# A change to a kernel

A Trainium2 kernel in raw Bass. Each change is traced through the code before it is run; then its result is given, and at the end why.

## The inputs

From the reference program:

~~~python
kernel_name = 'mk_decoder_postln_d1_seqx_r4_299f48'
~~~

The reference program's inputs, by name, type and shape:

~~~text
x: float32 [8, 512, 256]
ctx_1024: float32 [8, 64, 256]
L0_attn_ln_g: float32 [256]
L0_attn_ln_b: float32 [256]
L0_attn_W_in: float32 [1024, 256]
L0_attn_conv_w: float32 [512, 4]
L0_attn_conv_b: float32 [512]
L0_attn_W_x: float32 [48, 512]
L0_attn_W_dt: float32 [512, 16]
L0_attn_dt_bias: float32 [512]
L0_attn_A_log: float32 [512, 16]
L0_attn_D: float32 [512]
L0_attn_W_out: float32 [256, 512]
L0_xattn_Wq: float32 [256, 256]
L0_xattn_Wk: float32 [256, 256]
L0_xattn_Wv: float32 [256, 256]
L0_xattn_gru_wih: float32 [768, 256]
L0_xattn_gru_whh: float32 [768, 256]
L0_xattn_gru_bih: float32 [768]
L0_xattn_gru_bhh: float32 [768]
L0_xattn_slot_norm_w: float32 [256]
L0_xattn_input_norm_w: float32 [256]
L0_ffn_W_fc: float32 [1024, 256]
L0_ffn_W_proj: float32 [256, 1024]
~~~

## The kernel

This version passes the check below. Parts that the changes do not touch are left out, as marked.

~~~python
from contextlib import ExitStack
import concourse.bass as bass
from concourse import mybir
F32 = mybir.dt.float32
BF16 = mybir.dt.bfloat16
ALU = mybir.AluOpType
ACT = mybir.ActivationFunctionType
AX = mybir.AxisListType
P = 128
BATCH, L, E = 8, 512, 256
DIN, NS, DTR, KC = 512, 16, 16, 4
M = 64
F = 4 * E
NI = 3
ET, DT, FT, TT = E // P, DIN // P, F // P, L // P
BC = 2 * NS
PAIRS = NS // 2
GROUPS = DT * PAIRS
LAG = 2
SCALE = float(E) ** -0.5
LN_EPS, RMS_EPS = 1e-5, 1e-6
BETA, THRESHOLD, STEPS = 0.9, 1.0, 5
HR = 3
COLS = {}
_at = 0
for _name, _n in (("conv_w", DT * KC), ("conv_b", DT), ("dt_bias", DT), ("A_log", DT * NS), ("D", DT),
                  ("bih", 6), ("bhh", 6), ("slot_w", ET), ("input_w", ET), ("ln_g", ET), ("ln_b", ET)):
    COLS[_name] = slice(_at, _at + _n)
# ... lines 29 to 35 stand in the diff
c_sq c_ve c_rs c_norm x_full pnT_ready g_ready vw_ready sq_ready lnss_done rsb_done sc_done mx_done nmx_done ex_done
rz_done an0_done lnv_done rt_done eps_done newton_done an_done trz_ready nh_ready v1_done v2_done n_ready d_done e_done h_done
xs_done x2_stat x2_aggr x2_ve x2_rs x2_norm x2T_ready
f_full f_relu f_sq fd_full y_copied spike out_res out_stat out_aggr out_ve out_rs out_norm
xin_load xres_load ctx_load out_store
""".split()
def decoder_layer(nc, x, ctx_in, cols_d, w_inT, w_xT, w_dtT, w_outT, wq_d, wk_d, wv_d, wihT, whhT, w_fcT, w_prT, out):
    with ExitStack() as ctx:
        def sb(name, shape, dt=F32):
            return ctx.enter_context(nc.sbuf_tensor(name, shape, dt))
        def ps(name, shape):
            return ctx.enter_context(nc.psum_tensor(name, shape, F32))
        w_in = sb("w_in", [P, ET, 2 * DIN])
# ... lines 49 to 61 left out
        ident = sb("ident", [P, P])
        ones = sb("ones", [P, M])
        mhalf = sb("mhalf", [P, TT])
        rms_eps = sb("rms_eps", [P, 1])
        sel32 = sb("sel32", [3 * BC, BC])
        sel = sb("sel", [3 * BC, BC], BF16)
        reg_a = sb("reg_a", [P, 2060 + HR * 1024])
# ... lines 69 to 75 stand in the diff
        bcr = reg_a[0:3 * BC, 0:L]
        dtin = reg_a[3 * BC:3 * BC + DTR, L:2 * L]
        xn = reg_y[:, 0:2, :].rearrange("p a (b e) -> p (a b) e", e=E)
        xnT = reg_y[:, 2:4, :]
        sp = reg_y
        yv = reg_y
        xin = sb("xin", [P, TT, E])
        xres = sb("xres", [P, TT, E])
        u2 = sb("u2", [P, DT, L])
        sz = sb("sz", [P, DT, L])
        dt = sb("dt", [P, DT, L])
        dtu = sb("dtu", [P, DT, L])
# ... lines 88 to 90 left out
        hT = sb("hT", [P, ET, L])
        x2 = sb("x2", [P, TT, E])
# ... lines 93 to 98 left out
        sc = sb("sc", [M, L])
        an = sb("an", [M, L])
        rt = sb("rt", [M, L])
        gT = sb("gT", [P, ET, M])
        pnT = sb("pnT", [P, ET, M])
        vw = sb("vw", [M, 3 * E])
# ... lines 105 to 111 stand in the diff
        px = ps("px", [P, 2, L])
        s = {n: ctx.enter_context(nc.semaphore(n)) for n in COUNTS}
        late_weights_in = ctx.enter_context(nc.semaphore("late_weights_in"))
        weights_in = ctx.enter_context(nc.semaphore("weights_in"))
        consts_done = ctx.enter_context(nc.semaphore("consts_done"))
        params_done = ctx.enter_context(nc.semaphore("params_done"))
        setup_full = ctx.enter_context(nc.semaphore("setup_full"))
        setup_copied = ctx.enter_context(nc.semaphore("setup_copied"))
# ... lines 120 to 123 left out
        def col(name, j):
            return cols[:, COLS[name].start + j:COLS[name].start + j + 1]
# ... lines 126 to 146 left out
            body(BATCH + 1, False, False, True)
        SLOTS = GROUPS + LAG + 1
        SPIKE_OPS = 2 + 3 * (STEPS - 1)
        plan = {}
# ... lines 151 to 177 stand in the diff
                    slot_step(*step)
        def chunk_end(g):
            c, r = divmod(g - LAG, PAIRS)
            return c - 1 if 1 <= c <= DT and r == 0 else None
        @block.sync
        def _(sp_):
            for dst, src in loads:
                sp_.dma_start(dst[:], src).then_inc(weights_in, 16)
            for dst, src in late_loads:
                sp_.dma_start(dst[:], src).then_inc(late_weights_in, 16)
            sp_.wait_ge(weights_in, 16 * len(loads))
            sp_.wait_ge(arrived, 4)
            sp_.sem_clear(range(s[COUNTS[0]].num, s[COUNTS[-1]].num + 1))
            sp_.sem_clear(arrived)
            sp_.sem_inc(go, 1)
            def body(i, mamba, slots, ffn):
# ... lines 194 to 200 stand in the diff
                    sp_.wait_ge(s["out_norm"], TT)
                    sp_.dma_start(tokens(out, i - 2), acc.rearrange("p (i e) -> p i e", e=E)).then_inc(s["out_store"], 16)
                    waits += ["out_store"]
                if mamba:
                    if slots:
                        sp_.wait_ge(s["pnT_ready"], 2)
                    sp_.dma_start(ctxt[:], ctx_in[bass.ds(i, 1)].rearrange("a m e -> (a m) e")).then_inc(s["ctx_load"], 16)
# ... lines 208 to 216 left out
        def _(pool):
            pool.memset(ones[:], 1.0).then_inc(consts_done, 1)
            pool.memset(mhalf[:], -0.5).then_inc(consts_done, 1)
            pool.memset(rms_eps[:], RMS_EPS).then_inc(consts_done, 1)
            pool.memset(ident[:], 0.0).then_inc(consts_done, 1)
            pool.wait_ge(consts_done, 4)
            pool.affine_select(out=ident[:], in_=ident[:], compare_op=ALU.not_equal, fill=1.0, base=0,
                               pattern=[[-1, P]], channel_multiplier=1).then_inc(consts_done, 1)
# ... lines 225 to 231 stand in the diff
                    pool.wait_ge(s["c_ve"], 1)
                    pool.tensor_tensor(small[:, 2:3], small[:, 1:2], mhalf[0:M, 0:1], ALU.pow).then_inc(s["c_rs"], 1)
                elif step == "cand":
                    pool.wait_ge(s["n_ready"], ET * (k + 1))
                    pool.tensor_tensor(nh, hT[:].rearrange("p a t -> p (a t)"), nn, ALU.subtract).then_inc(s["d_done"], 1)
                elif (step, k) == ("final", 1):
                    rstd("x2")
# ... lines 239 to 262 stand in the diff
                        q = g % PAIRS
                        pool.wait_ge(s["scan_done"], g + 1)
                        pool.wait_ge(s["cb_ready"], 2 * q + 2)
                        pool.tensor_tensor(h[:, g % HR], h[:, g % HR], cb[:, 2 * q:2 * q + 2], ALU.mult).then_inc(s["hc_done"], 1)
                    if mamba and chunk_end(g) is not None:
                        c = chunk_end(g)
                        pool.wait_ge(s["ypost_done"], c + 1)
                        pool.tensor_tensor(yv[:, c], yv[:, c], sz[:, c], ALU.mult).then_inc(s["yz_done"], 1)
# ... lines 271 to 276 left out
        def _(pe):
            def merge_weights():
                pe.wait_ge(late_weights_in, 16 * len(late_loads))
                for e1 in range(ET):
                    for d in range(ET):
                        mm = pe.matmul(px[:, e1, 0:E], wk[:, d, e1 * P:(e1 + 1) * P], wq[:, d, :], start=(d == 0), stop=(d == ET - 1))
                mm.then_inc(setup_full, 1)
                for e1 in range(ET):
                    pe.wait_ge(setup_copied, e1 + 1)
                    for j in range(2):
                        for d in range(ET):
# ... lines 288 to 294 stand in the diff
                    if k == 1:
                        pe.wait_ge(s["c_norm"], 1)
                        for e in range(ET):
                            mm = pe.transpose(px[:, 0, e * M:(e + 1) * M], ctxt[:, e * P:(e + 1) * P], ident[0:M, 0:M])
                        mm.then_inc(s["x_full"], 1)
                    if k == 2:
                        pe.wait_ge(s["pnT_ready"], 2)
                        for e in range(ET):
                            for d in range(ET):
                                mm = pe.matmul(px[:, 1, e * M:(e + 1) * M], mqk[:, d, e * P:(e + 1) * P], pnT[:, d],
                                               start=(d == 0), stop=(d == ET - 1))
                        mm.then_inc(s["x_full"], 1)
                    if k == 3:
                        for j in range(2):
                            if j == 1:
                                pe.wait_ge(s["g_ready"], 2)
                            for d in range(ET):
                                mm = pe.matmul(px[0:M, j, 0:384], pnT[:, d], wvih[:, d, j * 384:(j + 1) * 384],
                                               start=(d == 0), stop=(d == ET - 1))
                            mm.then_inc(s["x_full"], 1)
                    return
                f0 = 4 + 10 * k
                if step == "norm":
                    pe.wait_ge(s["vw_ready"], 2)
                    if k:
                        pe.wait_ge(s["h_done"], k)
# ... lines 321 to 346 stand in the diff
                    for e in range(ET):
                        mm = pe.matmul(px[:, b, :], whh[:, e, (4 + j) * P:(5 + j) * P], hT[:, e], start=(e == 0), stop=(e == ET - 1))
                    mm.then_inc(s["x_full"], 1)
                elif step == "cand_x":
                    b = (j + 1) % 2
                    pe.wait_ge(s["nh_ready"], ET * k + j + 1)
                    pe.matmul(px[:, b, :], vw[:, (4 + j) * P:(5 + j) * P], an[:], start=True, stop=True).then_inc(s["x_full"], 1)
                elif step == "up":
                    ffn_up(k)
                elif step == "final":
                    if k == 0:
                        pe.wait_ge(s["h_done"], NI)
                        pe.wait_ge(s["v2_done"], 2 * NI)
                        for i2 in range(TT):
                            for e in range(ET):
                                o = (i2 % 2) * E + e * P
                                mm = pe.transpose(px[:, i2 // 2, o:o + P], hT[:, e, i2 * P:(i2 + 1) * P], ident[:])
                        mm.then_inc(s["x_full"], 1)
                    if k == 2:
                        pe.wait_ge(s["x2_norm"], TT)
                        for e in range(ET):
# ... lines 368 to 383 stand in the diff
                for c in range(DT):
                    mm = pe.matmul(pb[0:3 * BC + DTR, 2, :], w_x[:, c], u2[:, c], start=(c == 0), stop=(c == DT - 1))
                mm.then_inc(s["pre_full"], 1)
            def dt_proj():
# ... lines 388 to 392 left out
            def z_proj(c):
                if c >= 2:
                    pe.wait_ge(s["sz_ready"], c - 1)
                bank = py if c % 2 else pc
                for e in range(ET):
                    mm = pe.matmul(bank[:], w_in[:, e, (DT + c) * P:(DT + c + 1) * P], xnT[:, e], start=(e == 0), stop=(e == ET - 1))
                mm.then_inc(s["z_full"], 1)
            def ffn_up(f):
                if f < 2:
                    pe.wait_ge(s["x2T_ready"], 2)
                else:
                    pe.wait_ge(s["f_relu"], f - 1)
                for e in range(ET):
                    mm = pe.matmul(px[:, f % 2, :], w_fc[:, e, f * P:(f + 1) * P], x2T[:, e], start=(e == 0), stop=(e == ET - 1))
                mm.then_inc(s["f_full"], 1)
            def out_proj(c):
                for i2 in range(TT):
                    mm = pe.matmul(pb[:, i2, 0:E], yv[:, c, i2 * P:(i2 + 1) * P], w_out[:, c], start=(c == 0), stop=(c == DT - 1))
                    if c == DT - 1:
                        mm.then_inc(s["op_full"], 1)
            def ffn_down(i2):
                if i2 == 0:
                    pe.wait_ge(s["f_sq"], FT)
                for f in range(FT):
                    mm = pe.matmul(px[:, i2 // 2, (i2 % 2) * E:(i2 % 2 + 1) * E], hid[:, f, i2 * P:(i2 + 1) * P], w_pr[:, f],
                                   start=(f == 0), stop=(f == FT - 1))
                mm.then_inc(s["fd_full"], 1)
# ... lines 420 to 426 stand in the diff
                for j in range(2):
                    mm = pe.matmul(pb[:, 2 * (g % 2) + j, :], sel[:, n + j:n + j + 1].to_broadcast([3 * BC, P]), bcs[:], start=True, stop=True)
                mm.then_inc(s["bcb_full"], 1)
            def cbm(n):
                if n:
                    pe.wait_ge(s["cb_ready"], n)
                else:
                    pe.wait_ge(s["sz_ready"], DT)
                pe.matmul(pc[:], sel[:, NS + n:NS + n + 1].to_broadcast([3 * BC, P]), bcs[:], start=True, stop=True).then_inc(s["cb_full"], 1)
            def hsum(g):
# ... lines 437 to 440 left out
                for j in range(2):
                    for i2 in range(TT):
                        cols_ = slice(i2 * P, (i2 + 1) * P)
                        mm = pe.matmul(py[:, cols_], h[:, g % HR, j, cols_], ident[:], is_transpose=True,
                                       start=(q == 0 and j == 0 and i2 == 0), stop=(q == PAIRS - 1 and j == 1), skip_group_check=True)
                mm.then_inc(s["hsum_done"], 1)
            def y_back(c):
                pe.wait_ge(s["yt_ready"], c + 1)
                for i2 in range(TT):
                    mm = pe.transpose(pc[:, i2 * P:(i2 + 1) * P], yv[:, c, i2 * P:(i2 + 1) * P], ident[:])
                mm.then_inc(s["yback_full"], 1)
            def body(i, mamba, slots, ffn):
                def filler(position):
# ... lines 454 to 474 stand in the diff
                        if g == 0:
                            bcb(0)
                            cbm(0)
                            cbm(1)
                        if g + 1 < GROUPS:
# ... lines 480 to 513 stand in the diff
        def _(act):
            def merge_weights():
                act.wait_ge(setup_full, 1)
                act.activation(mqk[:], px[:, :, 0:E], ACT.Copy).then_inc(setup_copied, 1)
                for e1 in range(ET):
                    act.wait_ge(setup_full, 2 + e1)
# ... lines 520 to 525 stand in the diff
                    if k == 0:
                        act.activation(sc[:, 0:E], ctxt[:], ACT.Square, accum_out=small[:, 0:1]).then_inc(s["c_sq"], 1)
                    if k == 1:
                        act.wait_ge(s["x_full"], 1)
                        for e in range(ET):
                            act.activation(pnT[:, e], px[:, 0, e * M:(e + 1) * M], ACT.Copy, scale=col("input_w", e)).then_inc(s["pnT_ready"], 1)
                    if k == 2:
                        act.wait_ge(s["x_full"], 2)
# ... lines 534 to 541 left out
                if step == "norm":
                    if k:
                        act.wait_ge(s["h_done"], k)
                    act.activation(nn, hT[:].rearrange("p a t -> p (a t)"), ACT.Square).then_inc(s["sq_ready"], 1)
                    act.wait_ge(s["x_full"], f0 + 1)
                    act.activation(rt[:], px[M:2 * M, 0, :], ACT.Ln, scale=1.0 / E, bias=rms_eps[M:2 * M, :]).then_inc(s["lnss_done"], 1)
                    act.wait_ge(s["lnss_done"], k + 1)
                    act.activation(rt[:], rt[:], ACT.Exp, scale=-0.5).then_inc(s["rsb_done"], 1)
# ... lines 550 to 561 stand in the diff
                elif step == "cand_h":
                    act.wait_ge(s["x_full"], f0 + 7 + j)
                    act.activation(nh[:, j * L:(j + 1) * L], px[:, (j + 1) % 2, :], ACT.Identity, scale=0.5,
                                   bias=half_b[:, 4 + j:5 + j]).then_inc(s["nh_ready"], 1)
                elif step == "up":
                    act.wait_ge(s["f_full"], k + 1)
# ... lines 568 to 573 stand in the diff
                        act.activation(nn[:, j * L:(j + 1) * L], nh[:, j * L:(j + 1) * L], ACT.Tanh,
                                       bias=col("bih", 4 + j)).then_inc(s["n_ready"], 1)
                elif step == "final" and k == 3:
                    for e in range(ET):
                        act.wait_ge(s["x_full"], 4 + 10 * NI + 2 + e)
                        act.activation(x2T[:, e], px[:, e, :], ACT.Copy).then_inc(s["x2T_ready"], 1)
            def body(i, mamba, slots, ffn):
                def filler(position):
# ... lines 582 to 625 stand in the diff
                    act.activation(cb[:, n], pc[:], ACT.Copy).then_inc(s["cb_ready"], 1)
                def decay(g):
                    c, n = g // PAIRS, 2 * (g % PAIRS)
                    if g == 0:
                        act.wait_ge(s["da_zero"], 1)
                    if g % PAIRS == 0:
                        act.wait_ge(s["dt_ready"], c + 1)
# ... lines 633 to 637 left out
                for g in range(SLOTS):
                    if mamba:
# ... lines 640 to 648 left out
                        if g > LAG and (g - LAG) % PAIRS == PAIRS - 1:
                            c = (g - LAG) // PAIRS
                            act.wait_ge(s["hsum_done"], PAIRS * (c + 1))
                            act.wait_ge(s["dt_ready"], DT)
                            act.activation(yv[:, c], py[:], ACT.Copy).then_inc(s["yt_ready"], 1)
# ... lines 654 to 660 stand in the diff
                        act.wait_ge(s["post_full"], e + 1)
                        act.activation(hT[:, e], pb[:, e, :], ACT.Copy).then_inc(s["hT_loaded"], 1)
                meet(act, i + 2)
            iterations(act, body)
        @block.vector
        def _(dve):
# ... lines 667 to 687 left out
            def norm_stats(name, src):
                st, mv, var, _ = stats[name]
                for i2 in range(TT):
                    dve.bn_stats(st[:, i2], src[:, i2]).then_inc(s[f"{name}_stat"], 1)
                dve.wait_ge(s[f"{name}_stat"], TT)
                for i2 in range(TT):
                    dve.bn_aggr(mv[:, i2], st[:, i2]).then_inc(s[f"{name}_aggr"], 1)
                dve.wait_ge(s[f"{name}_aggr"], TT)
# ... lines 696 to 707 stand in the diff
                    spike(k)
                elif step == "out_stats":
                    dve.wait_ge(s["out_res"], 1)
                    norm_stats("out", memv)
                elif step == "out_norm":
# ... lines 713 to 719 stand in the diff
                        dve.tensor_scalar(small[:, 1:2], small[:, 0:1], 1.0 / E, RMS_EPS, ALU.mult, ALU.add).then_inc(s["c_ve"], 1)
                    if k == 1:
                        dve.wait_ge(s["c_rs"], 1)
                        dve.tensor_scalar(ctxt[:], ctxt[:], small[:, 2:3], None, ALU.mult).then_inc(s["c_norm"], 1)
                    return
# ... lines 725 to 731 stand in the diff
                    dve.tensor_scalar(small[:, 4:5], small[:, 3:4], -1.0, None, ALU.mult).then_inc(s["nmx_done"], 1)
                elif step == "soft":
                    dve.wait_ge(s["ex_done"], k + 1)
                    dve.reciprocal(small[:, 6:7], small[:, 5:6]).then_inc(s["rz_done"], 1)
                    dve.wait_ge(s["rz_done"], k + 1)
                    dve.tensor_scalar(an[:], sc[:], small[:, 6:7], None, ALU.mult).then_inc(s["an0_done"], 1)
                elif step == "renorm":
# ... lines 739 to 767 left out
            def spike(n):
                if n == 0:
                    dve.tensor_scalar(cnt, y_sb, THRESHOLD, None, ALU.is_gt).then_inc(s["spike"], 1)
# ... lines 771 to 782 left out
                if k == 2:
                    ins = dve.scalar_tensor_tensor(cnt, mem, THRESHOLD, cnt, ALU.is_gt, ALU.add)
                ins.then_inc(s["spike"], 1)
            memv = mem.rearrange("p (i e) -> p i e", e=E)
            accv = acc.rearrange("p (i e) -> p i e", e=E)
# ... lines 788 to 797 stand in the diff
                            for c in (c0, c0 + 1):
                                if t == 0:
                                    dve.wait_ge(s["uacc_ready"], c + 1)
                                else:
                                    dve.wait_ge(s["conv_step"], 3 * c0 + 2 * t + c - c0 - 1)
                                dve.scalar_tensor_tensor(u2[:, c], upad[:, c, t:t + L], col("conv_w", c * KC + t), u2[:, c],
                                                         ALU.mult, ALU.add).then_inc(s["conv_step"], 1)
                filler("u")
# ... lines 806 to 818 stand in the diff
                    dve.wait_ge(s["bc_split"], 2)
                    dve.tensor_copy(bcs[BC:2 * BC], bcr[BC:2 * BC]).then_inc(s["bc_split"], 1)
# ... lines 821 to 827 stand in the diff
                    dve.wait_ge(s["bcb_full"], g + 1)
                    if g % PAIRS == 0:
                        dve.wait_ge(s["dtu_ready"], c + 1)
                    dve.tensor_tensor(pb[:, b:b + 2, :], pb[:, b:b + 2, :], dtu[:, c:c + 1, :].to_broadcast([P, 2, L]),
                                      ALU.mult).then_inc(s["mul_done"], 1)
# ... lines 833 to 840 left out
                for g in range(SLOTS):
                    if mamba:
# ... lines 843 to 852 left out
                        if g == MERGE_SLOT and not slots:
                            dve.wait_ge(late_weights_in, 16 * len(late_loads))
                            dve.tensor_scalar(w_out[:], w_out[:], 0.5, None, ALU.mult)
                    filler(g)
                if mamba:
                    dve.wait_ge(s["xres_load"], 16)
                    for i2 in range(TT):
                        dve.wait_ge(s["op_full"], i2 + 1)
# ... lines 861 to 866 stand in the diff
                    dve.tensor_copy(y_sb, px[:].rearrange("p a t -> p (a t)")).then_inc(s["y_copied"], 1)
                meet(dve, i + 2)
            iterations(dve, body)
# ... lines 870 to 898 left out
~~~

## The check

Each version is built for the chip and then run in the instruction-level simulator with its race detector on. The run must end, and the outputs must be finite and agree with the reference within bounds. A version can fail by a data race, a semaphore race, a deadlock, NaN or inf, wrong values, a read of memory that it has not written, or a refusal by the build. The simulator fills memory that was never written with NaN and refuses most reads of bytes that still belong to an earlier tile.

## Change 1, to the kernel above

~~~diff
--- before.py
+++ after.py
@@ -29,7 +29,7 @@
     _at += _n
 NCOLS = _at
 COUNTS = """
-pre_stat pre_aggr pre_ve pre_rs pre_norm pre_full xnT_ready upad_zero uacc_ready conv_step uth_ready u_ready
+next_stat next_aggr next_ve next_rs next_norm next_full xnT_ready pre_full upad_zero uacc_ready conv_step uth_ready u_ready
 z_full zth_ready sz_ready bc_split dtin_ready sp_abs sp_exp sp_ln dt_ready dtu_ready da_zero yt_ready yback_full
 cb_full cb_ready bcb_full da_ready mul_done scan_done hc_done hsum_done ypost_done yz_done
 op_full res_done post_stat post_aggr post_ve post_rs post_norm post_full hT_loaded
@@ -69,7 +69,6 @@
         reg_y = sb("reg_y", [P, DT, L])
         upad = reg_a[:, 0:2060].rearrange("p (c t) -> p c t", c=DT)
         d_a = reg_a[:, 0:2048].rearrange("p (s n t) -> p s n t", s=2, n=2)
-        th = reg_a[:, 2060:2060 + 2048].rearrange("p (s t) -> p s t", s=4)
         h = reg_a[:, 2060:].rearrange("p (s n t) -> p s n t", s=HR, n=2)
         h2 = reg_a[:, 2060:].rearrange("p (s t) -> p s t", s=HR)
         d_a2 = reg_a[:, 0:2048].rearrange("p (s t) -> p s t", s=2)
@@ -105,7 +104,7 @@
         ctxt = sb("ctxt", [M, E])
         small = sb("small", [M, 8])
         stats = {n: (sb(f"{n}_st", [P, TT, 6]), sb(f"{n}_mv", [P, TT, 2]), sb(f"{n}_var", [P, TT]),
-                     sb(f"{n}_rstd", [P, TT])) for n in ("pre", "post", "x2", "out")}
+                     sb(f"{n}_rstd", [P, TT])) for n in ("next", "post", "x2", "out")}
         pb = ps("pb", [P, 4, L])
         py = ps("py", [P, L])
         pc = ps("pc", [P, L])
@@ -151,27 +150,31 @@
         def place(position, *steps):
             plan.setdefault(position, []).extend(steps)
         def place_round(k, positions):
-            parts = ([("norm", k)], [("score", k)], [("soft", k)], [("renorm", k), ("gate", k, 0)], [("gate", k, 1)],
-                     [("gate", k, 2)], [("gate", k, 3)], [("cand_h", k, 0)], [("cand_h", k, 1), ("cand_x", k, 0)],
-                     [("cand_x", k, 1), ("cand", k)], [("update", k)])
+            parts = ([("norm", k)], [("score", k), ("gate_h", k, 0)], [("soft", k)], [("colsum", k), ("renorm", k)],
+                     [("gate_x", k, 0), ("gate_h", k, 1), ("gate_x", k, 1)], [("gate_h", k, 2), ("gate_x", k, 2)],
+                     [("gate_h", k, 3), ("gate_x", k, 3)], [("cand_h", k, 0), ("cand_h", k, 1)],
+                     [("cand_x", k, 0), ("cand_x", k, 1), ("cand", k)], [("update", k)])
             for position, part in zip(positions, parts):
                 place(position, *part)
-        place("start", ("ctx", 0))
-        place("norm", ("ctx", 1), *(("spike", n) for n in range(3)))
-        place("u", ("ctx", 2), ("ctx", 3))
-        place_round(0, ("z", "x", "x", "dt", "dt", "dt", 0, 1, 2, 3, 4))
-        place("x", *(("spike", n) for n in range(3, 8)))
-        place("dt", *(("spike", n) for n in range(8, SPIKE_OPS)))
-        place(0, ("out_stats",))
-        place(2, ("out_norm",))
-        place_round(1, range(5, 16))
-        place_round(2, range(16, 27))
-        place(27, ("final", 0), ("final", 1))
-        place(28, ("final", 2), ("final", 3))
-        place(24, ("next_stats",))
-        for f in range(FT):
-            place(min(29 + f, SLOTS - 1), ("up", f))
-        FFN_STEPS, MAMBA_STEPS = ("spike", "out_stats", "out_norm"), ("next_stats",)
+        place("start", ("ctx", 0), ("ctx", 1), *(("spike", n) for n in range(7)))
+        place("u", ("ctx", 2))
+        place("z", ("ctx", 3))
+        place("dt", *(("spike", n) for n in range(7, 11)))
+        place(0, *(("spike", n) for n in range(11, 13)))
+        place(1, ("sp_exp",), *(("spike", n) for n in range(13, SPIKE_OPS)))
+        place(2, ("sp_ln",), ("out_stats",))
+        place(3, ("out_norm",), ("dt", 1))
+        place(5, ("dt", 2))
+        place(7, ("dt", 3))
+        for k in range(NI):
+            place_round(k, range(10 * k, 10 * k + 10))
+        place(25, ("next_stats",))
+        place(10 * NI, ("final", 0), ("final", 1))
+        place(10 * NI + 1, ("final", 2), ("final", 3))
+        place(32, ("up", 0))
+        place(33, ("up", 1), ("up", 2))
+        UPS_AFTER = range(3, FT)
+        FFN_STEPS, MAMBA_STEPS = ("spike", "out_stats", "out_norm"), ("next_stats", "sp_exp", "sp_ln", "dt")
         def take(position, slot_step, mamba, slots, ffn):
             for step in plan.get(position, ()):
                 if ffn if step[0] in FFN_STEPS else mamba if step[0] in MAMBA_STEPS else slots:
@@ -194,7 +197,6 @@
                 waits = []
                 if mamba:
                     sp_.dma_start(xres[:], tokens(x, i)).then_inc(s["xres_load"], 16)
-                    sp_.wait_ge(s["pre_norm"], TT)
                     sp_.dma_start(xin[:], tokens(x, (i + 1) % BATCH)).then_inc(s["xin_load"], 16)
                     waits += ["xres_load", "xin_load"]
                 if ffn:
@@ -225,7 +227,7 @@
             def rstd(name):
                 pool.wait_ge(s[f"{name}_ve"], 1)
                 pool.tensor_tensor(stats[name][3][:], stats[name][2][:], mhalf[:], ALU.pow).then_inc(s[f"{name}_rs"], 1)
-            rstd("pre")
+            rstd("next")
             meet(pool, 1)
             def slot_step(step, k=0, j=0):
                 if (step, k) == ("ctx", 0):
@@ -239,24 +241,27 @@
                 elif step == "out_stats":
                     rstd("out")
                 elif step == "next_stats":
-                    rstd("pre")
+                    rstd("next")
+                elif step == "dt":
+                    step_size(k)
+            def step_size(c):
+                pool.wait_ge(s["sp_ln"], c + 1)
+                pool.tensor_tensor(dt[:, c], dt[:, c], sp[:, c], ALU.add).then_inc(s["dt_ready"], 1)
+                pool.wait_ge(s["dt_ready"], c + 1)
+                pool.tensor_tensor(dtu[:, c], dt[:, c], u2[:, c], ALU.mult).then_inc(s["dtu_ready"], 1)
             def body(i, mamba, slots, ffn):
                 def filler(position):
                     take(position, slot_step, mamba, slots, ffn)
                 if mamba:
                     pool.memset(upad[:, :, 0:KC - 1], 0.0).then_inc(s["upad_zero"], 1)
-                for position in ("start", "norm", "u", "z", "x"):
+                for position in ("start", "u", "z"):
                     filler(position)
                 if mamba:
                     pool.wait_ge(s["conv_step"], (KC - 1) * DT)
                     pool.wait_ge(s["bc_split"], 5)
-                    pool.wait_ge(s["pre_full"], 7 + DT)
+                    pool.wait_ge(s["pre_full"], 2 * DT + 1)
                     pool.memset(d_a[:, :, :, 0:1], 0.0).then_inc(s["da_zero"], 1)
-                    for c in range(DT):
-                        pool.wait_ge(s["sp_ln"], c + 1)
-                        pool.tensor_tensor(dt[:, c], dt[:, c], sp[:, c], ALU.add).then_inc(s["dt_ready"], 1)
-                        pool.wait_ge(s["dt_ready"], c + 1)
-                        pool.tensor_tensor(dtu[:, c], dt[:, c], u2[:, c], ALU.mult).then_inc(s["dtu_ready"], 1)
+                    step_size(0)
                 filler("dt")
                 for g in range(SLOTS):
                     if mamba and g < GROUPS:
@@ -288,7 +293,15 @@
                             mm = pe.matmul(px[:, j, 0:384], wv[:, d, e1 * P:(e1 + 1) * P], wih[:, d, j * 384:(j + 1) * 384],
                                            start=(d == 0), stop=(d == ET - 1))
                     mm.then_inc(setup_full, 1)
+            def next_transposes():
+                pe.wait_ge(s["next_norm"], TT)
+                for e in range(ET):
+                    for i2 in range(TT):
+                        mm = pe.transpose(pb[:, 2 + e, i2 * P:(i2 + 1) * P], xn[:, i2, e * P:(e + 1) * P], ident[:])
+                    mm.then_inc(s["next_full"], 1)
             pe.wait_ge(weights_in, 16 * len(loads))
+            pe.wait_ge(consts_done, 5)
+            next_transposes()
             meet(pe, 1)
             def slot_step(step, k=0, j=0):
                 if step == "ctx":
@@ -321,26 +334,26 @@
                         pe.wait_ge(s["v2_done"], 2 * k)
                     pe.wait_ge(s["sq_ready"], k + 1)
                     for e in range(ET):
-                        pe.matmul(px[0:M, 1, :], gT[:, e], hT[:, e], start=(e == 0), stop=(e == ET - 1))
+                        pe.matmul(px[0:M, 0, :], gT[:, e], hT[:, e], start=(e == 0), stop=(e == ET - 1))
                         mm = pe.matmul(px[M:2 * M, 0, :], ones[:, 0:M], nn[:, e * L:(e + 1) * L], start=(e == 0), stop=(e == ET - 1))
                     mm.then_inc(s["x_full"], 1)
-                elif step == "soft":
+                elif step == "colsum":
+                    pe.wait_ge(s["sc_done"], k + 1)
+                    pe.wait_ge(s["lnss_done"], k + 1)
                     pe.wait_ge(s["an0_done"], k + 1)
-                    pe.wait_ge(s["lnss_done"], k + 1)
                     pe.matmul(px[0:M, 0, :], ones[0:M, :], an[:], start=True, stop=True).then_inc(s["x_full"], 1)
-                elif step == "gate":
+                elif step == "gate_h":
                     b = (j + 1) % 2
-                    if j == 0:
-                        pe.wait_ge(s["sc_done"], k + 1)
-                    elif j == 1:
+                    if j == 1:
                         pe.wait_ge(s["eps_done"], k + 1)
-                    else:
+                    elif j > 1:
                         pe.wait_ge(s["trz_ready"], 4 * k + j - 1)
                     for e in range(ET):
                         pe.matmul(px[:, b, :], whh[:, e, j * P:(j + 1) * P], hT[:, e], start=(e == 0), stop=False)
+                elif step == "gate_x":
                     if j == 0:
                         pe.wait_ge(s["an_done"], k + 1)
-                    pe.matmul(px[:, b, :], vw[:, j * P:(j + 1) * P], an[:], start=False, stop=True).then_inc(s["x_full"], 1)
+                    pe.matmul(px[:, (j + 1) % 2, :], vw[:, j * P:(j + 1) * P], an[:], start=False, stop=True).then_inc(s["x_full"], 1)
                 elif step == "cand_h":
                     b = (j + 1) % 2
                     pe.wait_ge(s["trz_ready"], 4 * k + 3 + j)
@@ -368,16 +381,9 @@
                             for i2 in range(TT):
                                 mm = pe.transpose(px[:, e, i2 * P:(i2 + 1) * P], x2[:, i2, e * P:(e + 1) * P], ident[:])
                             mm.then_inc(s["x_full"], 1)
-            def pre_a():
-                pe.wait_ge(s["pre_norm"], TT)
+            def u_proj(c):
                 for e in range(ET):
-                    for i2 in range(TT):
-                        mm = pe.transpose(pb[:, e, i2 * P:(i2 + 1) * P], xn[:, i2, e * P:(e + 1) * P], ident[:])
-                    mm.then_inc(s["pre_full"], 1)
-            def u_proj(c):
-                pe.wait_ge(s["xnT_ready"], 2)
-                for e in range(ET):
-                    mm = pe.matmul(pb[:, (2 + c) % 4, :], w_in[:, e, c * P:(c + 1) * P], xnT[:, e], start=(e == 0), stop=(e == ET - 1))
+                    mm = pe.matmul(pb[:, c, :], w_in[:, e, c * P:(c + 1) * P], xnT[:, e], start=(e == 0), stop=(e == ET - 1))
                 mm.then_inc(s["pre_full"], 1)
             def x_proj():
                 pe.wait_ge(s["u_ready"], DT)
@@ -420,7 +426,7 @@
             def bcb(g):
                 n = 2 * (g % PAIRS)
                 if g < 2:
-                    pe.wait_ge(s["sp_abs"], DT)
+                    pe.wait_ge(s["sp_abs"], 2 * g + 2)
                     pe.wait_ge(s["bc_split"], 5)
                 else:
                     pe.wait_ge(s["scan_done"], g - 1)
@@ -454,21 +460,18 @@
                     take(position, slot_step, mamba, slots, ffn)
                 filler("start")
                 if mamba:
-                    pre_a()
-                filler("norm")
-                if mamba:
                     for c in range(DT):
                         u_proj(c)
                 filler("u")
                 if mamba:
-                    for c in range(DT):
-                        z_proj(c)
+                    z_proj(0)
+                    z_proj(1)
                 filler("z")
                 if mamba:
                     x_proj()
-                filler("x")
-                if mamba:
                     dt_proj()
+                    z_proj(2)
+                    z_proj(3)
                 filler("dt")
                 for g in range(SLOTS):
                     if mamba:
@@ -480,34 +483,39 @@
                             bcb(g + 1)
                         if g + 1 < PAIRS:
                             cbm(2 * g + 2)
-                            cbm(2 * g + 3)
                         if chunk_end(g) is not None:
                             y_back(chunk_end(g))
                         if LAG <= g < GROUPS + LAG:
                             hsum(g - LAG)
+                        if g + 1 < PAIRS:
+                            cbm(2 * g + 3)
                         if g == MERGE_SLOT and not slots:
                             merge_weights()
                     filler(g)
-                    if mamba and g == GROUPS + LAG - 1:
-                        pe.wait_ge(s["scan_done"], GROUPS)
-                        pe.wait_ge(s["yz_done"], DT - 1)
-                        for c in range(DT - 1):
-                            out_proj(c)
+                if mamba:
+                    pe.wait_ge(s["scan_done"], GROUPS)
+                    pe.wait_ge(s["yz_done"], DT - 1)
+                    for c in range(DT - 1):
+                        out_proj(c)
+                    pe.wait_ge(s["yz_done"], DT)
+                    out_proj(DT - 1)
+                if slots:
+                    for f in UPS_AFTER:
+                        ffn_up(f)
+                if mamba:
+                    next_transposes()
                 if slots:
                     ffn_down(0)
                     ffn_down(1)
-                if mamba:
-                    pe.wait_ge(s["yz_done"], DT)
-                    out_proj(DT - 1)
-                if slots:
-                    ffn_down(2)
-                    ffn_down(3)
                 if mamba:
                     pe.wait_ge(s["post_norm"], TT)
                     for e in range(ET):
                         for i2 in range(TT):
                             mm = pe.transpose(pb[:, e, i2 * P:(i2 + 1) * P], x1[:, i2, e * P:(e + 1) * P], ident[:])
                         mm.then_inc(s["post_full"], 1)
+                if slots:
+                    ffn_down(2)
+                    ffn_down(3)
                 meet(pe, i + 2)
             iterations(pe, body)
         @block.scalar
@@ -520,6 +528,11 @@
                     act.activation(wvih[:, e1, :].rearrange("p (j n) -> p j n", n=384), px[:, :, 0:384], ACT.Copy).then_inc(setup_copied, 1)
             act.wait_ge(weights_in, 16 * len(loads))
             act.activation(neg_a[:], cols[:, COLS["A_log"]], ACT.Exp).then_inc(a_done, 1)
+            def next_copies():
+                for e in range(ET):
+                    act.wait_ge(s["next_full"], e + 1)
+                    act.activation(xnT[:, e], pb[:, 2 + e, :], ACT.Identity, scale=col("ln_g", e), bias=col("ln_b", e)).then_inc(s["xnT_ready"], 1)
+            next_copies()
             meet(act, 1)
             def slot_step(step, k=0, j=0):
                 if step == "ctx":
@@ -550,12 +563,12 @@
                 elif step == "score":
                     act.wait_ge(s["nmx_done"], k + 1)
                     act.activation(sc[:], sc[:], ACT.Exp, bias=small[:, 4:5], accum_out=small[:, 5:6]).then_inc(s["ex_done"], 1)
-                elif step == "soft":
+                elif step == "colsum":
                     act.wait_ge(s["x_full"], f0 + 2)
                     act.activation(rt[:], px[0:M, 0, :], ACT.Ln, bias=rms_eps[0:M, :]).then_inc(s["lnv_done"], 1)
                     act.wait_ge(s["lnv_done"], k + 1)
                     act.activation(rt[:], rt[:], ACT.Exp, scale=-1.0).then_inc(s["rt_done"], 1)
-                elif step == "gate":
+                elif step == "gate_x":
                     act.wait_ge(s["x_full"], f0 + 3 + j)
                     act.activation(xs[:, j // 2, (j % 2) * L:(j % 2 + 1) * L], px[:, (j + 1) % 2, :], ACT.Tanh, scale=0.5,
                                    bias=half_b[:, j:j + 1]).then_inc(s["trz_ready"], 1)
@@ -568,6 +581,12 @@
                     act.activation(hid[:, k], px[:, k % 2, :], ACT.Relu).then_inc(s["f_relu"], 1)
                     act.wait_ge(s["f_relu"], k + 1)
                     act.activation(hid[:, k], hid[:, k], ACT.Square).then_inc(s["f_sq"], 1)
+                elif step == "sp_exp":
+                    act.activation(sp[:, 1:], sp[:, 1:], ACT.Exp, scale=-1.0).then_inc(s["sp_exp"], 1)
+                elif step == "sp_ln":
+                    act.wait_ge(s["sp_exp"], 2)
+                    for c in range(1, DT):
+                        act.activation(sp[:, c], sp[:, c], ACT.Ln, bias=1.0).then_inc(s["sp_ln"], 1)
                 elif step == "cand":
                     for j in range(ET):
                         act.wait_ge(s["v2_done"], ET * k + j + 1)
@@ -582,44 +601,40 @@
                     take(position, slot_step, mamba, slots, ffn)
                 filler("start")
                 if mamba:
-                    for e in range(ET):
-                        act.wait_ge(s["pre_full"], e + 1)
-                        act.activation(xnT[:, e], pb[:, e, :], ACT.Identity, scale=col("ln_g", e), bias=col("ln_b", e)).then_inc(s["xnT_ready"], 1)
-                filler("norm")
-                if mamba:
                     act.wait_ge(s["upad_zero"], 1)
                     for j in range(DT):
-                        act.wait_ge(s["pre_full"], 3 + j)
-                        act.activation(upad[:, j, KC - 1:], pb[:, (2 + j) % 4, :], ACT.Copy)
-                        act.activation(u2[:, j], pb[:, (2 + j) % 4, :], ACT.Identity, scale=col("conv_w", j * KC + KC - 1),
+                        act.wait_ge(s["pre_full"], j + 1)
+                        act.activation(upad[:, j, KC - 1:], pb[:, j, :], ACT.Copy)
+                        act.activation(u2[:, j], pb[:, j, :], ACT.Identity, scale=col("conv_w", j * KC + KC - 1),
                                        bias=col("conv_b", j)).then_inc(s["uacc_ready"], 1)
                 filler("u")
+                def z_tanh(j):
+                    act.wait_ge(s["z_full"], j + 1)
+                    act.activation(sz[:, j], (py if j % 2 else pc)[:], ACT.Tanh, scale=0.5).then_inc(s["zth_ready"], 1)
+                def softplus_parts(c):
+                    act.wait_ge(s["pre_full"], DT + 2 + c)
+                    act.activation(dt[:, c], pb[:, c, :], ACT.Relu, bias=col("dt_bias", c))
+                    act.activation(sp[:, c], pb[:, c, :], ACT.Abs, bias=col("dt_bias", c)).then_inc(s["sp_abs"], 1)
                 if mamba:
                     for j in range(DT):
                         act.wait_ge(s["conv_step"], 6 * (j // 2) + 5 + j % 2)
-                        if j >= 2:
-                            act.wait_ge(s["u_ready"], j - 1)
-                        act.activation(th[:, j % 2], u2[:, j], ACT.Tanh, scale=0.5).then_inc(s["uth_ready"], 1)
-                    for j in range(DT):
-                        act.wait_ge(s["z_full"], j + 1)
-                        if j >= 2:
-                            act.wait_ge(s["sz_ready"], j - 1)
-                        act.activation(th[:, 2 + j % 2], (py if j % 2 else pc)[:], ACT.Tanh, scale=0.5).then_inc(s["zth_ready"], 1)
+                        act.activation(dtu[:, j], u2[:, j], ACT.Tanh, scale=0.5).then_inc(s["uth_ready"], 1)
+                    z_tanh(0)
+                    z_tanh(1)
                 filler("z")
                 if mamba:
-                    act.wait_ge(s["pre_full"], 7)
+                    act.wait_ge(s["pre_full"], DT + 1)
                     act.activation(dtin, pb[3 * BC:3 * BC + DTR, 2, :], ACT.Copy).then_inc(s["dtin_ready"], 1)
-                filler("x")
-                if mamba:
-                    for c in range(DT):
-                        act.wait_ge(s["pre_full"], 8 + c)
-                        act.activation(dt[:, c], pb[:, c, :], ACT.Relu, bias=col("dt_bias", c))
-                        act.activation(sp[:, c], pb[:, c, :], ACT.Abs, bias=col("dt_bias", c)).then_inc(s["sp_abs"], 1)
-                    act.wait_ge(s["sp_abs"], DT)
-                    act.activation(sp[:], sp[:], ACT.Exp, scale=-1.0).then_inc(s["sp_exp"], 1)
+                    softplus_parts(0)
+                    act.wait_ge(s["sp_abs"], 1)
+                    act.activation(sp[:, 0], sp[:, 0], ACT.Exp, scale=-1.0).then_inc(s["sp_exp"], 1)
                     act.wait_ge(s["sp_exp"], 1)
-                    for c in range(DT):
-                        act.activation(sp[:, c], sp[:, c], ACT.Ln, bias=1.0).then_inc(s["sp_ln"], 1)
+                    act.activation(sp[:, 0], sp[:, 0], ACT.Ln, bias=1.0).then_inc(s["sp_ln"], 1)
+                    softplus_parts(1)
+                    z_tanh(2)
+                    z_tanh(3)
+                    softplus_parts(2)
+                    softplus_parts(3)
                 filler("dt")
                 def cb_copy(n):
                     act.wait_ge(s["cb_full"], n + 1)
@@ -654,7 +669,11 @@
                         if g == MERGE_SLOT and not slots:
                             merge_weights()
                     filler(g)
-                if mamba:
+                if slots:
+                    for f in UPS_AFTER:
+                        slot_step("up", f)
+                if mamba:
+                    next_copies()
                     if slots:
                         act.wait_ge(s["x_full"], 4 + 10 * NI + 1)
                     for e in range(ET):
@@ -696,12 +715,12 @@
                 dve.tensor_scalar(var[:], mv[:, :, 1], LN_EPS, None, ALU.add).then_inc(s[f"{name}_ve"], 1)
             def norm_apply(name, src, dst):
                 _, mv, _, rstd = stats[name]
-                if name != "pre":
-                    dve.wait_ge(s[f"{name}_rs"], 1)
+                dve.wait_ge(s[f"{name}_rs"], 1)
                 for i2 in range(TT):
                     dve.tensor_scalar(dst[:, i2], src[:, i2], mv[:, i2, 0:1], rstd[:, i2:i2 + 1], ALU.subtract,
                                       ALU.mult).then_inc(s[f"{name}_norm"], 1)
-            norm_stats("pre", xin)
+            norm_stats("next", xin)
+            norm_apply("next", xin, xn)
             meet(dve, 1)
             def slot_step(step, k=0, j=0):
                 if step == "spike":
@@ -713,7 +732,7 @@
                     norm_apply("out", memv, accv)
                 elif step == "next_stats":
                     dve.wait_ge(s["xin_load"], 16)
-                    norm_stats("pre", xin)
+                    norm_stats("next", xin)
                 if step == "ctx":
                     if k == 0:
                         dve.wait_ge(s["c_sq"], 1)
@@ -725,7 +744,7 @@
                 f0 = 4 + 10 * k
                 if step == "score":
                     dve.wait_ge(s["rsb_done"], k + 1)
-                    dve.tensor_tensor(sc[:], px[0:M, 1, :], rt[:], ALU.mult).then_inc(s["sc_done"], 1)
+                    dve.tensor_tensor(sc[:], px[0:M, 0, :], rt[:], ALU.mult).then_inc(s["sc_done"], 1)
                     dve.wait_ge(s["sc_done"], k + 1)
                     dve.tensor_reduce(small[:, 3:4], sc[:], AX.X, ALU.max).then_inc(s["mx_done"], 1)
                     dve.wait_ge(s["mx_done"], k + 1)
@@ -788,10 +807,10 @@
             def body(i, mamba, slots, ffn):
                 def filler(position):
                     take(position, slot_step, mamba, slots, ffn)
+                def gate(c):
+                    dve.wait_ge(s["zth_ready"], c + 1)
+                    dve.scalar_tensor_tensor(sz[:, c], sz[:, c], 1.0, (py if c % 2 else pc)[:], ALU.add, ALU.mult).then_inc(s["sz_ready"], 1)
                 filler("start")
-                if mamba:
-                    norm_apply("pre", xin, xn)
-                filler("norm")
                 if mamba:
                     for c0 in (0, 2):
                         for t in range(KC - 1):
@@ -806,13 +825,12 @@
                 if mamba:
                     for c in range(DT):
                         dve.wait_ge(s["uth_ready"], c + 1)
-                        dve.scalar_tensor_tensor(u2[:, c], th[:, c % 2], 1.0, u2[:, c], ALU.add, ALU.mult).then_inc(s["u_ready"], 1)
-                    for c in range(DT):
-                        dve.wait_ge(s["zth_ready"], c + 1)
-                        dve.scalar_tensor_tensor(sz[:, c], th[:, 2 + c % 2], 1.0, (py if c % 2 else pc)[:], ALU.add, ALU.mult).then_inc(s["sz_ready"], 1)
+                        dve.scalar_tensor_tensor(u2[:, c], dtu[:, c], 1.0, u2[:, c], ALU.add, ALU.mult).then_inc(s["u_ready"], 1)
+                    gate(0)
+                    gate(1)
                 filler("z")
                 if mamba:
-                    dve.wait_ge(s["pre_full"], 7)
+                    dve.wait_ge(s["pre_full"], DT + 1)
                     dve.tensor_copy(bcs[:], pb[0:3 * BC, 2, :]).then_inc(s["bc_split"], 1)
                     dve.wait_ge(s["bc_split"], 1)
                     dve.tensor_tensor(bcr, pb[0:3 * BC, 2, :], bcs[:], ALU.subtract).then_inc(s["bc_split"], 1)
@@ -821,7 +839,8 @@
                     dve.tensor_copy(bcs[2 * BC:3 * BC], bcr[2 * BC:3 * BC]).then_inc(s["bc_split"], 1)
                     dve.wait_ge(s["bc_split"], 4)
                     dve.tensor_tensor(bcs[2 * BC:3 * BC], bcr[2 * BC:3 * BC], bcs[2 * BC:3 * BC], ALU.subtract).then_inc(s["bc_split"], 1)
-                filler("x")
+                    gate(2)
+                    gate(3)
                 filler("dt")
                 def mul(g):
                     c, b = g // PAIRS, 2 * (g % 2)
@@ -861,6 +880,7 @@
                         dve.scalar_tensor_tensor(xres[:, i2], xres[:, i2], 2.0, pb[:, i2, 0:E], ALU.mult, ALU.add).then_inc(s["res_done"], 1)
                     dve.wait_ge(s["res_done"], TT)
                     norm_stats("post", xres)
+                    norm_apply("next", xin, xn)
                     norm_apply("post", xres, x1)
                 if slots:
                     dve.wait_ge(s["fd_full"], TT)
~~~

### Trace

**1. Hunks in order.**
- COUNTS: `pre_*` becomes `next_*`; `pre_full` stays but no longer counts transposes.
- `th` is dropped; stats are keyed "next".
- `plan`: rounds at slots 0–9, 10–19, 20–29; new steps `sp_exp`, `sp_ln`, `dt`, `colsum`, `gate_h`, `gate_x`; `UPS_AFTER`.
- SP: the `pre_norm` wait before the `xin` DMA is removed.
- Pool: `rstd("next")`, `step_size(c)`, `pre_full` threshold 9.
- PE: `next_transposes` to pb banks 2,3; scores to px bank 0; gate split; `u_proj` to bank c; `bcb` wait 2g+2; z/x/dt reordered; tail reordered.
- ACT: `next_copies`, `z_tanh` into sz, tanh(u) into dtu, softplus per chunk.
- DVE: `gate(c)` in place, `norm_apply("next")` at the tail.

**2. Counts on `pre_full`.** `u_proj` gives 1–4, `x_proj` 5, `dt_proj` presumably 6–9 (its lines are left out). ACT waits j+1, then DT+1=5, then DT+2+c=6..9; DVE waits 5; Pool waits 2·DT+1=9. These agree. The prologue touches only `next_*` and `xnT_ready`, which lie inside the `sem_clear` range because `next_stat` is COUNTS[0].

**3. `xin` without its wait.** Does the DMA overwrite tokens still being normalised? `norm_apply("next", xin, xn)` now runs in the prologue or before `meet(dve, i + 2)` of the previous body, and SP issues the DMA in the next body. The body of `meet` is left out; the old code let it order the Pool's `pre_rs` before `norm_apply("pre")`, which skipped that wait. Slot 25 reads the new tokens after `xin_load` 16.

**4. Prologue chain.** DVE stats → Pool `rstd("next")` → DVE `next_rs` 1 → four `next_norm` → PE, which also waits `consts_done` 5 (four memsets and the select) → `next_full` → ACT after `weights_in`. No cycle. Whether the left-out DVE setup rewrites the ln columns is not visible.

**5. reg_y overlap.** xn is chunks 0,1, xnT is chunks 2,3, and sp and yv are all four. Does softplus overwrite xnT while z_proj(2) or z_proj(3) reads it? ACT order is parts(0), parts(1), `z_tanh(2)`, `z_tanh(3)`, parts(2). `z_tanh(3)` waits `z_full` 4, so all z matmuls have ended before sp[:,2] is written. parts(0) and parts(1) hit dead xn.

At the tail, DVE writes xn over yv[:,0:2] after all four `op_full` waits. Those come from `out_proj(3)`, and PE matmuls complete in order per the Trainium skill's TensorE page, so every yv read is over. xnT over yv[:,2:4] follows `next_full`, later still.

**6. PSUM pb.** `next_transposes` writes banks 2,3 after `next_norm`; DVE passed `res_done` TT before that, so its reads of pb[:, i2] are over. Post transposes use banks 0,1. In the next body `u_proj(c)` fills bank c after the meet. `x_proj` reuses bank 2 after `u_ready` 4, which follows ACT's read of bank 2 through conv. `bcb(0)` takes banks 0,1 after `sp_abs` 2, and `bcb(1)` banks 2,3 after `sp_abs` 4; each Abs comes after its Relu on a strict FIFO.

**7. z and dtu scratch.** `z_proj(2)` reuses pc after `sz_ready` 1, `z_proj(3)` py after 2; `gate(0)` and `gate(1)` precede DVE's bc work, so neither wait is circular. `gate(c)` reads and writes the same sz elements after `zth_ready`. dtu holds tanh(u) until `u_ready`; the Pool's first dtu write follows `pre_full` 9, hence `x_proj`, hence `u_ready` 4. Closed.

**8. `sp_exp` with its wait gone.** The old Exp was preceded by `act.wait_ge(s["sp_abs"], DT)`; now sp[:,1:] is read with no such line. Is Abs → Exp on ACT unordered? PE in slot 0 issues `bcb(1)`, which waits `sp_abs` 4, and only then `cbm(2)`. Any ACT `cb_copy(2)` waits `cb_full` 3, which therefore follows the fourth Abs. The step sits in slot 1's filler, after that slot's main work. Which slot copies cb 2 is in left-out lines 640–648. Since PE issues it in slot 0, slot 0 or 1 fits, but the printed lines do not prove it. `sp_ln` waits `sp_exp` 2, the second increment; `sp_ln` then reaches 4.

**9. Later step sizes.** Chunk 1 at Pool slot 3 waits `sp_ln` 2 (ACT slot 2); chunks 2,3 come at slots 5,7. Group 8 first needs chunk 1, group 16 chunk 2. yv is first written at slot 9 after `dt_ready` 4. No cycle.

**10. px in a round.** Score goes to partitions 0–63 and the square sum to 64–127, both in bank 0 with interleaved groups. Do the starts clear each other? The Trainium skill's PSUM page makes the zero region bank × written quadrants; these use quadrants 0,1 and 2,3, so they are independent. DVE's read of the score follows `rsb_done`, hence ACT's Ln.

`colsum` waits `sc_done`, `lnss_done` and `an0_done`. `gate_h(0)` opens bank 1: for k=0 free by `vw_ready` 2, later by `v2_done` 2k. `colsum` in bank 0 does not touch it before `gate_x(0)` adds. `gate_h(1)` waits `eps_done`; j=2,3 wait `trz_ready` 4k+1, 4k+2. `x_full` runs f0+1 norm, f0+2 colsum, f0+3..6 gates, f0+7..10 cand: unchanged.

**11. Tail and cbm order.** `cbm(2g+3)` follows `hsum(g-2)`, which needs cb entries up to 2g-3, already copied. `out_proj` waits `scan_done` 32 and `yz_done`. Ups 3–7 alternate px banks behind `f_relu`; `ffn_down(0)` waits `f_sq` 8. ACT does ups, then `next_copies`, then the post copies; PE matches this order. In the bodies without mamba the next and post parts vanish on every engine together.

**12. Weighing.** No printed line yields a fault. The riskiest new access is the Exp over sp[:,1:], closed by `bcb(1)`'s `sp_abs` 4 ahead of `cbm(2)`, provided slot 1 has copied cb 2; a race there is the leading alternative. The next risk is the group check on the shared bank 0. The version is expected to pass.

Verdict before the run: it passes the check (chance of passing: 75 in 100).

### Result

The version passed the check.

## Why change 1 passed

A near version failed with a data race:

~~~text
RaceCondition: Single-core race (core 0)
WRITE(reg_y) without proper synchronization with prior op READ(reg_y) which is PE instruction #31, but this WRITE is only synchronized with PE instructions through #27.
Prior Instruction I-653 :  PE Matmult wait:S[sz_ready]>=2 out=[dt.float32@py_set:[[512, 128], [1, 512]]] in=[dt.float32@reg_y_set+1024:[[2048, 128], [1, 512]], dt.float32@w_in_set+896:[[2048, 128], [1, 128]]] start_tensor_calc=True stop_tensor_calc=False tile_size=(128, 128) tile_position=(0, 0) 
[cut]
~~~

From that version to this one:

~~~diff
--- before.py
+++ after.py
@@ -631,8 +631,9 @@
                     act.wait_ge(s["sp_exp"], 1)
                     act.activation(sp[:, 0], sp[:, 0], ACT.Ln, bias=1.0).then_inc(s["sp_ln"], 1)
-                    for c in range(1, DT):
-                        softplus_parts(c)
+                    softplus_parts(1)
                     z_tanh(2)
                     z_tanh(3)
+                    softplus_parts(2)
+                    softplus_parts(3)
                 filler("dt")
                 def cb_copy(n):
~~~

The tightest place is `reg_y`, which holds both `xnT = reg_y[:, 2:4, :]` and `sp = reg_y`. PE now issues `z_proj(2)` and `z_proj(3)` after `dt_proj()`, so xnT is still being read while softplus results arrive. `softplus_parts(c)` waits only for `pre_full` at `DT + 2 + c`, 8 for chunk 2, which a matmul ahead of both z projections raises.

In this version ACT runs `z_tanh(3)` first, and its `act.wait_ge(s["z_full"], j + 1)` asks for 4, the increment on the last matmul of `z_proj(3)`. Only then does `softplus_parts(2)` write chunk 2, the first xnT half. Chunks 0 and 1 cover only xn, whose transposes are done.

The near version looped through chunks 1 to 3 before either tanh. Its message names a PE matmul waiting `sz_ready` >= 2, writing `py`, reading `reg_y_set+1024` and `w_in_set+896`: that is `z_proj(3)`, first half of xnT. The writer is not printed, but of the lines that moved only the Abs into `sp[:, 2]` writes the bytes read there; the message has the write synchronised only through PE #27 against the read at #31.

The kernel before the change was protected twice: PE issued all four z projections before `dt_proj()`, and all four z tanhs, up to `z_full` 4, preceded softplus on ACT.

The deciding rule, from code and message: a write by another engine over an alias needs a wait that follows the alias's last reader.

On a chip. No chip run of this version is shown, and a pass in the simulator leaves that open.

The trace in hindsight. The forecast was right. Step 5 decided it: it ran ACT's order and found `z_tanh(3)` waiting `z_full` 4 before sp[:,2] is written, the very pair behind the near version's message, which names the read and leaves the writer unprinted. Step 8 rested on left-out lines for the slot that copies cb 2; the pass shows the simulator found the Exp over `sp[:, 1:]` ordered, though not by which path. Step 3 leaned on the unprinted `meet`, and step 2 on the unprinted body of `dt_proj`; the pass agrees with both. Step 12's doubt about the group check on bank 0 is also settled for this version.

To carry over. When projections are moved later past writes to a buffer that aliases their input, check that each overwriting chunk follows a wait on the last projection's own count or on that of a later PE matmul, not merely on a result that PE raises before it.
